# A change to a kernel

A Trainium2 kernel in raw Bass for eight cores. Each change is traced through the code before it is run; then its result is given, and at the end why.

## The inputs

From the reference program:

~~~python
kernel_name = 'mk_decoder_postln_d1_seqx_r8_95b9ea'
~~~

The reference program's inputs, by name, type and shape, before any split over the cores:

~~~text
x: float32 [16, 56, 256]
ctx_2048: float32 [16, 1500, 256]
mask_BxS2_ik0: int32 [16, 1500]
L0_attn_Wq: float32 [256, 256]
L0_attn_bq: float32 [256]
L0_attn_Wk: float32 [256, 128]
L0_attn_bk: float32 [128]
L0_attn_Wv: float32 [256, 128]
L0_attn_bv: float32 [128]
L0_attn_Wo: float32 [256, 256]
L0_attn_bo: float32 [256]
L0_attn_Wr: float32 [256, 16]
L0_attn_br: float32 [16]
L0_xattn_Wq: float32 [256, 256]
L0_xattn_bq: float32 [256]
L0_xattn_Wk: float32 [256, 256]
L0_xattn_bk: float32 [256]
L0_xattn_Wv: float32 [256, 256]
L0_xattn_bv: float32 [256]
L0_xattn_Wo: float32 [256, 256]
L0_xattn_bo: float32 [256]
L0_xattn_ln_gamma: float32 [256]
L0_xattn_ln_beta: float32 [256]
L0_xattn_residual_scale: float32 []
L0_ffn_weight_up: float32 [1024, 256]
L0_ffn_weight_down: float32 [256, 1024]
L0_ffn_norm_weight: float32 [256]
L0_ffn_gamma: float32 [256]
~~~

## The kernel

This version passes the check below. Parts that the changes do not touch are left out, as marked.

~~~python
from contextlib import ExitStack
import numpy as np
import concourse.bass as bass
from concourse import mybir
F32 = mybir.dt.float32
F32R = mybir.dt.float32r
BF16 = mybir.dt.bfloat16
I32 = mybir.dt.int32
ALU = mybir.AluOpType
ACT = mybir.ActivationFunctionType
AX = mybir.AxisListType
CORES = 8
BATCH, SEQ, D = 16, 56, 256
B = BATCH // CORES
CTX = 1500
NH, HD = 16, 16
NKV = 8
HID = 1024
SLOT = 64
KD = D // 128
HB = HID // 128
HG = 4
HN = HID // HG
CT = 125
NT = CTX // CT
NCH = 3
CH = CTX // NCH
TPC = NT // NCH
CHUNKS = B * NCH
PIECES = 2 + TPC
QUAD = 4 * SEQ
PAIR = 2 * SEQ
HQ = 2 * QUAD
RING = 4
PR = 5
CR = 3
CS = 4
WP = 4
HC = CH // 2
BEFORE = 23
LATE = (2, 2, 2, 2, 2, 1, 1, 1)
TWO_SLOTS = 10
SUMS_AT = 1
TERNARY_TILES = (3, 4, 5, 6, 7, 8, 9, 10)
FINISH_TILES = (14, 16)
LATE_ROWS_AT = 11
WARM_FIRST, WARM_OUT, WARM_NORM = 12, 3, 23
SCALE = float(HD) ** -0.5
CLIP = 50.0
EXP_MAX = float(np.exp(np.float64(CLIP)))
EXP_MIN = float(np.exp(np.float64(-CLIP)))
NEG = -1e30
MAGIC = 1.5 * 2.0 ** 23
QB = 127.0
# ... lines 55 to 57 left out
C_BV1, C_BQ2, C_BK2, C_BV2, C_BR, C_RS = 192, 194, 196, 198, 200, 201
C_HALF = 202
K_ALL = 204
W_QK, W_V, W_R, W_FIRST = 0, 384, 512, 544
def spread(ap, axis, n):
    ap = ap.unsqueeze(axis)
    shape = list(ap.shape)
    shape[axis] = n
    return ap.to_broadcast(shape)
def build(nc, x, xT, ctx_in, mask, w_first, w_o, w_q2, w_k2, w_v2, w_o2, w_up, w_down,
          rows_early, rows_late, consts, out):
    with ExitStack() as ctx:
        def sb(name, shape, dt=F32):
            return ctx.enter_context(nc.sbuf_tensor(name, shape, dt))
        def sem(name):
            return ctx.enter_context(nc.semaphore(name))
        SC = ctx.enter_context(nc.psum_tensor("SC", [128, 3, 2, 512], F32))
        A = [ctx.enter_context(nc.psum_tensor(f"A{i}", [128, 512], F32)) for i in range(2)]
        W = [SC[:, 2, i, :] for i in range(2)]
        ring = [W[0], W[1], A[0], A[1]]
        S = [SC[:, i // 2, i % 2, :] for i in range(4)]
        kc = sb("kc", [128, K_ALL])
        ident = kc[:, K_ID:K_ID + 128]
        d8 = kc[:, K_D8:K_D8 + 8]
        d2 = kc[:, C_HALF:C_HALF + 2]
        dj = kc[:, K_DJ:K_DJ + 2]
        dh = kc[0:SLOT, K_DH:K_DH + 16]
        rl = sb("rl", [128, R_LATE])
        sgam, lng_rs = (rl[:, r:r + D] for r in (R_FG, R_LNG))
        ones = sb("ones", [128, 128])
        warm_w = sb("warm_w", [128, 128], BF16)
        ones_b = sb("ones_b", [128, SLOT], BF16)
        half = sb("half", [128, 1])
        neg_half = sb("neg_half", [128, 1])
        neg_magic = sb("neg_magic", [128, 1])
        wo2 = sb("wo2", [128, KD, D])
        wk = [sb(f"wk_{s}", [128, KD, D], F32R) for s in ("hi", "lo")]
        wv = [sb(f"wv_{s}", [128, KD, D], F32R) for s in ("hi", "lo")]
# ... lines 96 to 105 left out
        rs2 = sb("rs2", [128, 1])
        mski = sb("mski", [CT, B * NT], I32)
        mscale = sb("mscale", [CT, B * NT])
        mbias = sb("mbias", [CT, B * NT])
        x1 = sb("x1", [128, D])
        x1b = sb("x1b", [128, D])
        q2 = sb("q2", [128, KD, 128])
        o2T = sb("o2T", [128, KD, 128])
        craw = sb("craw", [128, CR, 2, KD, HC])
        chi = sb("chi", [128, CS, 2, KD, HC], F32R)
        clo = sb("clo", [128, CS, 2, KD, HC], F32R)
        kst = [sb(f"kst{b}", [128, KD, CTX]) for b in range(B)]
        v2 = [sb(f"v2_{b}", [128, NT, NH // 2, 4, HD]) for b in range(B)]
        wk_raw, wv_raw = (sb(f"w{c}_raw", [128, KD * D])[:, :] for c in "kv")
        with ExitStack() as lent:
            def early(name, shape, dt=F32):
                return lent.enter_context(nc.sbuf_tensor(name, shape, dt))
# ... lines 123 to 132 left out
            qT = early("qT", [128, 2, 128])
            pe = early("pe", [128, 2 * NKV * SLOT])
            kbd = early("kbd", [128, 2, NKV * SEQ])
            vbd = early("vbd", [128, 2, NKV, 32])
            pT = early("pT", [128, NKV, 128])
            oT = rcos[:, 0:D].rearrange("p (k n) -> p k n", k=KD)
            y1 = qk[:, 0:D]
            x1T = qkr[:, 0:D].rearrange("p (k n) -> p k n", k=KD)
            er = early("er", [SLOT, SLOT])
            sg = [early(f"sg{i}", [SLOT, SEQ + 4]) for i in range(3)]
            m8 = early("m8", [SLOT, 8])
            negm = early("negm", [SLOT, SEQ], BF16)
            drop = early("drop", [SLOT, NH, SEQ], BF16)
            st_max = early("st_max", [128, NH])
            st_sum = early("st_sum", [128, NH])
            st_rec = early("st_rec", [128, NH])
            stats1 = early("stats1", [128, 6])
            mv1 = early("mv1", [128, 2])
            eps1 = early("eps1", [128, 1])
            rstd1 = early("rstd1", [128, 1])
        pe4 = pe[:, :].rearrange("p (g j k) -> p g j k", g=NKV, j=2)[:, :, :, 0:SEQ]
        pe3 = pe[:, :].rearrange("p (h k) -> p h k", k=SLOT)[:, :, 0:SEQ]
        qbd = [sb(f"qbd{b}", [128, KD, 2, SEQ]) for b in range(B)]
        P = [sb(f"P{i}", [CT, 2 * HQ]) for i in range(PR)]
        swapped = sb("swapped", [128, KD, SEQ])
        rec = sb("rec", [128, KD, SEQ])
        num = sb("num", [128, KD, SEQ])
        small = sb("small", [128, 36])
        stats2, mv2, stats3, mv3, stats4, mv4 = (
            small[:, o:o + n] for o, n in ((0, 6), (6, 2), (8, 6), (14, 2), (16, 6), (22, 2)))
        eps, eps3, rstd, rstd3, root, scale3 = (small[:, 24 + i:25 + i] for i in range(6))
        umax, least, unit, quant, s5 = (small[:, 30 + i:31 + i] for i in range(5))
        rows = craw[:, 0, :, :, :].rearrange("p h k n -> p (h k n)")
        dl, x2 = (rows[:, D * i:D * i + D] for i in range(2))
        rows_2 = craw[:, 1, :, :, :].rearrange("p h k n -> p (h k n)")
        xn, ffn, y3 = (rows_2[:, D * i:D * i + D] for i in range(3))
        th = up_raw[:, 0:HID]
        xqT = sb("xqT", [128, KD, 128], BF16)
        hT = [c[:, 0:2, :, :, :].rearrange("p c h k n -> p (c h k n)")[:, 0:HID].rearrange("p (k n) -> p k n", k=HB)
              for c in (chi, clo)]
        turned = [A[0], A[1], W[0], S[0]]
        const_in = sem("const_in")
        xT_in = sem("xT_in")
        w1_in = sem("w1_in")
        w1_rest_in = sem("w1_rest_in")
        re_in = sem("re_in")
        re_late_in = sem("re_late_in")
        x_in = sem("x_in")
        wk_in = sem("wk_in")
        wv_in = sem("wv_in")
        c0_in = [sem(f"c0_in{i}") for i in range(2)]
        c_in = [sem(f"c_in{i}") for i in range(CR)]
# ... lines 185 to 256 left out
        p2_exp = sem("p2_exp")
        p2_clip = sem("p2_clip")
        pv_done = sem("pv_done")
        den_steps = sem("den_steps")
        num_steps = sem("num_steps")
        o2_ready = sem("o2_ready")
# ... lines 263 to 281 left out
        VALUES = range(2, PIECES)
        ORDER = [(n, r) for n in range(CHUNKS) for r in (*VALUES, 0, 1)]
        RINGS = [i % RING for i in range(BEFORE)] + [(3, 0, 1)[i % 3] for i in range(len(ORDER) - BEFORE)]
        def column(p):
            r, rg = divmod(p, 4)
            return 4 * (rg % 2) + 2 * (rg // 2) + r
        def slot_of(t):
            return t % 2 if t < TWO_SLOTS else (t - TWO_SLOTS + 2) % 3
        def use_before(t):
            return max((j for j in range(t) if slot_of(j) == slot_of(t)), default=None)
        def ahead(t):
            return min(t + (2 if t < TWO_SLOTS - 2 else 3), B * NT)
        def between(t):
            return BEFORE + sum(LATE[:t]), BEFORE + sum(LATE[:t + 1])
        def chunk_in(n):
            return c_in[n % CR], 16 * (n // CR + (n % CR > 0))
        def low_count(n, h):
            return h + 1 if n == 0 else n + 2
        def bank_of(i):
            return ring[RINGS[i]]
        def last_piece(ring_bank, end):
            return max((j for j in range(end) if RINGS[j] == ring_bank), default=None)
        def k_count(i):
            return sum(r < 2 for _, r in ORDER[:i + 1])
        def v_count(i):
            return sum(r >= 2 for _, r in ORDER[:i + 1])
        def hT_group(part, g):
            n = HB // HG
            return hT[part][:, n * g:n * g + n, :].rearrange("p k n -> p (k n)")
        SUMS_NEXT = min(i for i in range(between(SUMS_AT)[1], len(ORDER)) if RINGS[i] == 3)
        def steps_with(t, tiles):
            return [step for step, tile in enumerate(tiles) if tile == t]
        def ternary_part(i, part):
            n = KD * HID // WP
            return (up_raw, down_raw)[i], slice(n * part, n * part + n)
        def at(n, r):
            return ORDER.index((n, r))
        def chunk_end(n):
            return max(at(n, r) for r in range(PIECES)) + 1
        block = ctx.enter_context(nc.Block())
        @block.sync
        def _(sp):
            def chunk(n):
                if n >= CR:
                    sp.wait_ge(clo_ready, low_count(n - CR, 1))
                sp.dma_start(craw[:, n % CR, :, :, :], ctx_in[n, :, :, :, :]).then_inc(c_in[n % CR], 16)
# ... lines 328 to 331 left out
            sp.dma_start(w1[:, :, W_QK:W_V], w_first[:, :, W_QK:W_V]).then_inc(w1_in, 16)
            sp.dma_start(kc[:, :], consts).then_inc(const_in, 16)
            sp.dma_start(re[:, R_BQK:R_BO1], rows_early[R_BQK:R_BO1].partition_broadcast(128)).then_inc(re_in, 16)
            sp.dma_start(w1[:, :, W_V:W_FIRST], w_first[:, :, W_V:W_FIRST]).then_inc(w1_rest_in, 16)
# ... lines 336 to 347 left out
            chunk(5)
            sp.dma_start(wo2[:, :, :], w_o2).then_inc(wo2_in, 16)
            sp.dma_start(rl[:, :], rows_late.partition_broadcast(128)).then_inc(rl_in, 16)
            sp.wait_ge(y3_ready, 1)
# ... lines 352 to 354 left out
        def _(te):
# ... lines 356 to 429 left out
            def masks():
                te.wait_ge(drop_ready, 1)
                for j in range(2):
                    for b in range(B):
                        rows_b = slice(32 * b, 32 * b + 32)
                        mm = te.matmul(S[j][SLOT * b:SLOT * b + SLOT, 0:NKV * SEQ], ones_b[rows_b, :],
                                       drop[rows_b, NKV * j:NKV * j + NKV, :], start=False, stop=True)
                    mm.then_inc(s1_ready, 1)
            products = ((0, 0), (1, 0), (0, 1))
            def bank_free(ring_bank, end=len(ORDER)):
                before = last_piece(ring_bank, end)
                if before is not None:
                    if ORDER[before][1] < 2:
                        te.wait_ge(k_ready, k_count(before))
                    else:
                        te.wait_ge(v_ready, v_count(before))
            def product(i, s):
                n, r = ORDER[i]
                bank = bank_of(i)
                wi, ci = products[s]
                half = (r - 2) // 2 if r >= 2 else 1
                if s == 0:
                    bank_free(RINGS[i], i)
                    if i == SUMS_NEXT:
                        te.wait_ge(w_means, 1)
                    if n == 0:
                        te.wait_ge(chi0_ready, half + 1)
                    else:
                        te.wait_ge(chi_ready, n)
                if n == 0 and r in (0, 2) and s < 2:
                    te.wait_ge((whi_ready, wlo_ready)[s], 2 - r // 2)
                if ci == 1:
                    te.wait_ge(clo_ready, low_count(n, half))
                c = (chi, clo)[ci]
                for k in range(KD):
                    first, last = s == 0 and k == 0, s == 2 and k == KD - 1
                    if r < 2:
                        mm = te.matmul(bank[:, 0:CH].rearrange("p (h n) -> p h n", h=2),
                                       wk[wi][:, k, 128 * r:128 * r + 128],
                                       c[:, n % CS, :, k, :], start=first, stop=last)
                    else:
                        at_half = CT * (r % 2)
                        mm = te.matmul(bank[0:CT, 0:D], c[:, n % CS, half, k, at_half:at_half + CT],
                                       wv[wi][:, k, :], start=first, stop=last)
                if s == 2:
                    mm.then_inc(piece_ready, 1)
            def parts(first, last, steps):
                for s in steps:
                    for i in range(first, last):
                        product(i, s)
            def pieces(first, last):
                for i in range(first, last):
                    parts(i, i + 1, range(3))
            def scores(u):
                if u < B * NT:
                    b, i = divmod(u, NT)
                    if i % TPC == 0:
                        te.wait_ge(k_ready, max(k_count(at(b * NCH + i // TPC, r)) for r in range(2)))
                    if i == 0:
                        te.wait_ge(qbd_ready, b + 1)
                    if use_before(u) is not None:
                        te.wait_ge(p2_exp, use_before(u) + 1)
                    if u == TWO_SLOTS:
                        bank_free(0)
                        bank_free(1)
                if u > 0:
                    te.wait_ge(s2_ready, u)
                for r in range(KD):
                    for rg in range(4):
                        t = u - rg // 2
                        if 0 <= t < B * NT:
                            b, i = divmod(t, NT)
                            rows_g = slice(32 * rg, 32 * rg + 32)
                            c = QUAD * (rg // 2) + PAIR * r
                            mm = te.matmul(SC[0:CT, slot_of(t), rg % 2, c:c + PAIR],
                                           kst[b][rows_g, r, CT * i:CT * i + CT], qbd[b][rows_g, r, :, :],
                                           start=rg < 2 and r == 0, stop=rg >= 2 and r == KD - 1)
                mm.then_inc(s2_ready, 1)
            def weigh(t):
                b, i = divmod(t, NT)
                te.wait_ge(p2_clip, t + 1)
                if i == 0:
                    te.wait_ge(set_den, b + 1)
                    bank_free(RING - B + b)
                if i % TPC == 0:
                    te.wait_ge(v_ready, max(v_count(at(b * NCH + i // TPC, r)) for r in range(2, PIECES)))
                for k in range(KD):
                    for e in range(2):
                        for g in range(4):
                            p = 4 * k + g
                            c = PAIR * column(p) + SEQ * e
                            mm = te.matmul(A[b][32 * g:32 * g + 32, SEQ * (2 * k + e):SEQ * (2 * k + e) + SEQ],
                                           v2[b][0:CT, i, p, 2 * e:2 * e + 2, :], P[t % PR][:, c:c + SEQ],
                                           start=i == 0 and k == e == 0, stop=i == NT - 1 and k == e == 1)
                mm.then_inc(pv_done, 1)
            def out_bias():
                te.wait_ge(rl_in, 16)
                te.wait_ge(wo2_in, 16)
                te.wait_ge(num_steps, 2)
                te.matmul(A[0][:, 0:D], ones[0:1, :], rl[0:1, R_BO2:R_BO2 + D], start=True, stop=False)
            def out_project():
                te.wait_ge(o2_ready, B)
                for k in range(KD):
                    mm = te.matmul(A[0][:, 0:D], o2T[:, k, :], wo2[:, k, :], start=False, stop=k == KD - 1)
                mm.then_inc(d3_ready, 1)
            def keep_warm(bank, n):
                for _ in range(n):
                    te.matmul(bank[:, 0:512], warm_w[:, :], spread(warm_w[:, :], 1, 4), start=True, stop=True)
            te.wait_ge(set_warm, 1)
            keep_warm(S[0], WARM_FIRST)
            parts(0, 4, range(3))
            stage1(0)
            stage1(1)
            stage1(2)
            parts(4, 6, range(3))
            stage1(3)
            parts(6, 10, range(2))
            masks()
            parts(6, 10, (2,))
            pieces(10, 12)
            parts(12, 16, range(2))
            stage1(4)
            parts(12, 16, (2,))
            stage1(5)
            pieces(16, 17)
            stage1(6)
# ... lines 556 to 561 left out
            scores(1)
            for t in range(B * NT):
                if t < len(LATE):
                    pieces(*between(t))
                for u in range(ahead(t - 1) + 1 if t else 2, ahead(t) + 1):
                    scores(u)
                weigh(t)
# ... lines 569 to 573 left out
            out_bias()
            keep_warm(SC[:, 1, 0, :], WARM_OUT)
            out_project()
            keep_warm(SC[:, 1, 0, :], WARM_NORM)
            te.wait_ge(w_ternary, 2 * WP)
            te.wait_ge(xq_ready, 1)
# ... lines 580 to 587 left out
            def turn(g):
                te.wait_ge(h_ready, g + 1)
                for k in range(HN // 128):
                    mm = te.transpose(turned[g][:, 128 * k:128 * k + 128], th[:, HN * g + 128 * k:HN * g + 128 * k + 128],
                                      ident)
                mm.then_inc(hT_ready, 1)
            def down(g, part):
                te.wait_ge((hThi_ready, hTlo_ready)[part], g + 1)
                for k in range(HB // HG * g, HB // HG * (g + 1)):
                    mm = te.matmul(W[1][:, 0:D], hT[part][:, k, :], wdn[:, k, :],
                                   start=part == 0 and k == 0, stop=part == 1 and k == HB - 1)
                return mm
            for g in range(HG - 1):
# ... lines 601 to 609 left out
        def _(se):
            def split_weights(i):
                hi, r, arrived = ((wv[0], wv_raw, wv_in), (wk[0], wk_raw, wk_in))[i]
                se.wait_ge(arrived, 16)
                se.copy(hi[:, :, :].rearrange("p k n -> p (k n)"), r).then_inc(whi_ready, 1)
            def take_piece(i):
                n, r = ORDER[i]
                b, c = divmod(n, NCH)
                bank = bank_of(i)
                se.wait_ge(piece_ready, i + 1)
                if r < 2:
                    se.activation(kst[b][:, r, CH * c:CH * c + CH], bank[:, 0:CH], ACT.Identity,
                                  bias=kc[:, C_BK2 + r:C_BK2 + r + 1]).then_inc(k_ready, 1)
                else:
                    se.copy(v2[b][0:CT, TPC * c + r - 2, :, 0:4:3, :],
                            bank[0:CT, 0:D].rearrange("p (g e d) -> p g e d", e=2, d=HD)).then_inc(v_ready, 1)
            def take_pieces(first, last):
                for i in range(first, last):
                    take_piece(i)
            def split_high(n):
                arrived, count = chunk_in(n)
                se.wait_ge(arrived, count)
                if n >= CS:
                    se.wait_ge(piece_ready, chunk_end(n - CS))
                se.copy(chi[:, n % CS, :, :, :], craw[:, n % CR, :, :, :]).then_inc(chi_ready, 1)
            def magnitudes(part):
                n = KD * HID // WP
                cols = slice(n * part, n * part + n)
                se.wait_ge(up_in, 16)
                se.activation(wup[:, :, :].rearrange("p k n -> p (k n)")[:, cols], up_raw[:, cols], ACT.Abs,
                              accum_out=wsum[:, 0, part:part + 1]).then_inc(w_abs, 1)
            def self_exponentials(j):
                se.wait_ge(s1_sub, j + 1)
                se.activation(pe4[:, :, j, :], pe4[:, :, j, :], ACT.Exp, scale=SCALE).then_inc(p1_exp, 1)
            def exponentials(t):
                se.wait_ge(s2_ready, t + 2)
                if t >= PR:
                    se.wait_ge(pv_done, t - PR + 1)
                se.activation(P[t % PR][:, :].rearrange("p (a n) -> p a n", a=2), SC[0:CT, slot_of(t), :, 0:HQ], ACT.Exp,
                              bias=mbias[:, t:t + 1], scale=mscale[:, t:t + 1]).then_inc(p2_exp, 1)
            split_weights(0)
            take_pieces(0, 4)
            se.wait_ge(set_cols, 2)
            se.wait_ge(route_ready, 1)
            se.activation(er[:, :], S[1][0:SLOT, 0:SLOT], ACT.Exp, bias=nbr[0:SLOT, :], scale=-1.0).then_inc(er_ready, 1)
            split_weights(1)
            se.wait_ge(qT_ready, 1)
            se.copy(qT[:, :, :].rearrange("p j n -> p (j n)"), S[0][:, 0:256]).then_inc(qT_copied, 1)
            split_high(1)
            take_pieces(4, 6)
            split_high(2)
            take_pieces(6, 8)
            self_exponentials(0)
            take_pieces(8, 10)
            self_exponentials(1)
            take_pieces(10, 11)
            split_high(3)
            take_pieces(11, 12)
            for part in range(2):
                magnitudes(part)
            se.wait_ge(pT_ready, 1)
            se.copy(pT[:, 0:4, :].rearrange("p g n -> p (g n)"), S[0]).then_inc(pTa_copied, 1)
            take_pieces(12, 16)
            se.wait_ge(oT_ready, 1)
            for j in range(2):
                se.activation(oT[:, j, :], S[0][:, 128 * j:128 * j + 128], ACT.Identity,
                              bias=kc[:, C_BV1 + j:C_BV1 + j + 1]).then_inc(oT_copied, 1)
            take_pieces(16, 17)
            split_high(4)
            take_pieces(17, 18)
            magnitudes(2)
            take_pieces(18, 20)
            se.wait_ge(x1T_ready, 1)
            se.copy(x1T[:, :, :].rearrange("p j n -> p (j n)"), S[2][:, 0:256]).then_inc(x1T_copied, 1)
            take_pieces(20, 22)
            se.wait_ge(q2_ready, 1)
            for r in range(KD):
                se.activation(q2[:, r, :], S[3][:, 128 * r:128 * r + 128], ACT.Identity,
                              bias=kc[:, C_BQ2 + r:C_BQ2 + r + 1]).then_inc(q2_copied, 1)
            magnitudes(3)
            take_pieces(22, BEFORE)
            se.wait_ge(set_mask, 2)
            for t in range(B * NT):
                exponentials(t)
                if t < len(LATE):
                    take_pieces(*between(t))
                if t == 1:
                    split_high(5)
            se.wait_ge(xqT_ready, 1)
            se.activation(xqT[:, 0, :], W[0][:, 0:128], ACT.Identity, bias=neg_magic[:, :]).then_inc(xqT_copied[0], 1)
            se.wait_ge(s5_ready, 1)
            for g in range(HG):
                se.wait_ge(up_ready, g + 1)
                se.activation(th[:, HN * g:HN * g + HN], S[g][:, 0:HN], ACT.Tanh, scale=s5).then_inc(tanh_ready, 1)
            for g in range(HG):
                se.wait_ge(hT_ready, g + 1)
                se.copy(hT_group(0, g), turned[g][:, 0:HN]).then_inc(hThi_ready, 1)
            se.wait_ge(y3_ready, 1)
            se.dma_start(out[1, :, :], y3[SLOT:SLOT + SEQ, :]).then_inc(y_out, 16)
        @block.gpsimd
        def _(ge):
            ge.memset(ones[:, :], 1.0).then_inc(set_ones, 1)
            ge.memset(ones_b[:, :], 1.0).then_inc(set_ones, 1)
            ge.memset(neg_half[:, :], -0.5).then_inc(set_ones, 1)
            ge.memset(neg_magic[:, :], -MAGIC).then_inc(set_ones, 1)
            ge.memset(half[:, :], 0.5).then_inc(set_ones, 1)
            ge.memset(v2[0][:, :, :, 1:3, :], 1.0).then_inc(set_den, 1)
            ge.wait_ge(x_in, 16)
            ge.wait_ge(re_late_in, 16)
            ge.wait_ge(s1_sub, 2)
            ge.tensor_tensor(xb[:, :], xt[:, :], re[:, R_BO1:R_BO1 + D], ALU.add).then_inc(xb_ready, 1)
            ge.wait_ge(set_ones, 3)
            ge.wait_ge(y1_eps, 1)
            ge.tensor_tensor(rstd1[:, :], eps1[:, :], neg_half[:, :], ALU.pow).then_inc(y1_rstd, 1)
            ge.wait_ge(qbd_ready, 2)
            ge.memset(v2[1][:, :, :, 1:3, :], 1.0).then_inc(set_den, 1)
            for o, of, power, s in ((rstd, eps, neg_half, 1), (root, eps, half, 2), (scale3, eps, neg_half, 2),
                                    (rstd3, eps3, neg_half, 3), (rstd, eps, neg_half, 4)):
# ... lines 728 to 730 left out
        def _(ve):
            heads = "p (h d) -> p h d"
            def first_high(h):
                ve.wait_ge(c0_in[h], 16)
                ve.tensor_copy(chi[:, 0, h, :, :], craw[:, 0, h, :, :]).then_inc(chi0_ready, 1)
            def first_low(h):
                ve.wait_ge(chi0_ready, h + 1)
                ve.tensor_tensor(clo[:, 0, h, :, :], craw[:, 0, h, :, :], chi[:, 0, h, :, :].bitcast(F32),
                                 ALU.subtract).then_inc(clo_ready, 1)
            def split_low(n):
                ve.wait_ge(chi_ready, n)
                if n >= CS:
                    ve.wait_ge(piece_ready, chunk_end(n - CS))
                ve.tensor_tensor(clo[:, n % CS, :, :, :], craw[:, n % CR, :, :, :],
                                 chi[:, n % CS, :, :, :].bitcast(F32), ALU.subtract).then_inc(clo_ready, 1)
            def weights_low(i):
                hi, lo, r = ((wv[0], wv[1], wv_raw), (wk[0], wk[1], wk_raw))[i]
                ve.wait_ge(whi_ready, i + 1)
                ve.tensor_tensor(lo[:, :, :].rearrange("p k n -> p (k n)"), r,
                                 hi[:, :, :].rearrange("p k n -> p (k n)").bitcast(F32), ALU.subtract)\
                  .then_inc(wlo_ready, 1)
            def down_magnitudes(part):
                ve.wait_ge(down_in, 16)
                _, cols = ternary_part(1, part)
                ve.tensor_reduce(wsum[:, 1, part:part + 1], down_raw[:, cols], AX.X, ALU.add,
                                 apply_absolute_value=True).then_inc(w_abs, 1)
            sig = [0]
            def sig_step(ins):
                sig[0] += 1
                ins.then_inc(sig_steps, 1)
            def sig_wait():
                ve.wait_ge(sig_steps, sig[0])
            def route(part):
                if part == 0:
                    ve.wait_ge(er_ready, 1)
                    sig_step(ve.tensor_scalar(er[:, :], er[:, :], 1.0, None, ALU.add))
                    sig_wait()
                    sig_step(ve.reciprocal(sg[0][:, 0:SEQ], er[:, 0:SEQ]))
                elif part <= 4:
                    now, nxt = sg[0 if part == 1 else 1 + part % 2], sg[1 + (part - 1) % 2]
                    sig_wait()
                    sig_step(ve.max(m8[:, :], now[:, :]))
                    sig_wait()
                    sig_step(ve.match_replace(nxt[:, :], m8[:, :], now[:, :], -1.0))
                else:
                    sig_wait()
                    ve.tensor_scalar(negm[:, :], sg[2][:, 0:SEQ], 0.0, NEG, ALU.is_ge, ALU.mult).then_inc(negm_ready, 1)
            def ternary(step):
                i, part = divmod(step, WP)
                r, cols = ternary_part(i, part)
                o = (wup, wdn)[i][:, :, :].rearrange("p k n -> p (k n)")[:, cols]
                below = o if i == 0 else o.bitcast(F32)
                if step == 0:
                    ve.wait_ge(w_bounds, 2)
                ve.tensor_scalar(o, r[:, cols], wneg[:, i:i + 1], None, ALU.is_lt).then_inc(w_below, 1)
                ve.wait_ge(w_below, step + 1)
                ve.scalar_tensor_tensor(o, r[:, cols], wpos[:, i:i + 1], below, ALU.is_gt, ALU.subtract)\
                  .then_inc(w_ternary, 1)
            def queries(b):
                src = q2[:, :, SLOT * b:SLOT * b + SEQ]
                ve.wait_ge(q2_copied, KD)
                ve.tensor_tensor(qbd[b][:, :, :, :], spread(src, 2, 2), spread(spread(d2, 1, KD), 3, SEQ), ALU.mult)\
                  .then_inc(qbd_ready, 1)
            ve.memset(warm_w[:, :], 1.0).then_inc(set_warm, 1)
            ve.memset(pe[:, :], 0.0).then_inc(set_zero, 1)
            ve.memset(o2T[:, :, :], 0.0).then_inc(set_zero, 1)
            ve.memset(sg[0][:, SEQ:SEQ + 4], 2.0).then_inc(set_zero, 1)
            first_high(0)
# ... lines 799 to 802 left out
            ve.wait_ge(const_in, 16)
            ve.tensor_scalar(nbr[:, :], kc[:, C_BR:C_BR + 1], -1.0, None, ALU.mult).then_inc(set_cols, 1)
            ve.tensor_scalar(rs[:, :], kc[:, C_RS:C_RS + 1], 0.0, 0.3, ALU.max, ALU.min).then_inc(set_cols, 1)
            ve.wait_ge(re_in, 16)
            ve.wait_ge(qk_ready, 1)
            ve.tensor_tensor(qk[:, :], S[2][:, 0:384], re[:, R_BQK:R_BQK + 384], ALU.add).then_inc(qk_biased, 1)
            q3, r3 = (a[:, :].rearrange(heads, d=HD) for a in (qk, qkr))
            ve.wait_ge(qk_biased, 1)
# ... lines 811 to 816 left out
            ve.wait_ge(rope_sin, 2)
            ve.tensor_tensor(qkr[:, :], qkr[:, :], rcos[:, :], ALU.add).then_inc(roped, 1)
            route(0)
            ve.wait_ge(kT_ready, 1)
            for b in range(B):
                ve.tensor_tensor(kbd[:, b, :].rearrange("p (g k) -> p g k", g=NKV),
                                 spread(S[1][:, SLOT * b:SLOT * b + SEQ], 1, NKV), spread(d8, 2, SEQ), ALU.mult)\
                  .then_inc(kbd_ready, 1)
            weights_low(1)
# ... lines 826 to 828 left out
            ve.wait_ge(negm_ready, 1)
            ve.tensor_tensor(drop[:, :, :], spread(negm[:, :], 1, NH), spread(dh, 2, SEQ), ALU.mult)\
              .then_inc(drop_ready, 1)
            split_low(1)
            ve.wait_ge(v1_ready, 1)
            for b in range(B):
                ve.tensor_tensor(vbd[:, b, :, :].rearrange("p g (j d) -> p g j d", j=2),
                                 spread(S[3][:, 128 + 128 * b:256 + 128 * b].rearrange("p (g d) -> p g d", d=HD), 2, 2),
                                 spread(spread(dj, 2, HD), 1, NKV), ALU.mult).then_inc(vbd_ready, 1)
            for j in range(2):
                ve.wait_ge(s1_ready, j + 1)
                s3 = S[j][:, 0:NKV * SEQ].rearrange("p (g k) -> p g k", g=NKV)
                ve.tensor_reduce(st_max[:, 8 * j:8 * j + 8], s3, AX.X, ALU.max).then_inc(s1_max, 1)
                ve.wait_ge(s1_max, j + 1)
                ve.tensor_tensor(pe4[:, :, j, :], s3, spread(st_max[:, 8 * j:8 * j + 8], 2, SEQ), ALU.subtract)\
                  .then_inc(s1_sub, 1)
            ve.wait_ge(mask_in, 16)
            ve.tensor_scalar(mbias[:, :], mski[:, :], 0.5, None, ALU.is_gt).then_inc(set_mask, 1)
            ve.wait_ge(set_mask, 1)
            ve.tensor_scalar(mscale[:, :], mbias[:, :], SCALE, None, ALU.mult).then_inc(mask_read, 1)
            ve.wait_ge(mask_read, 1)
            ve.tensor_scalar(mbias[:, :], mbias[:, :], CLIP, -CLIP, ALU.mult, ALU.add).then_inc(set_mask, 1)
            ve.wait_ge(p1_exp, 2)
            ve.tensor_reduce(st_sum[:, :], pe3, AX.X, ALU.add).then_inc(p1_sum, 1)
            ve.wait_ge(p1_sum, 1)
            ve.reciprocal(st_rec[:, :], st_sum[:, :]).then_inc(p1_rec, 1)
            ve.wait_ge(p1_rec, 1)
            ve.tensor_tensor(pe3, pe3, spread(st_rec[:, :], 2, SEQ), ALU.mult).then_inc(p1_norm, 1)
            split_low(2)
            ve.wait_ge(pT_ready, 2)
# ... lines 859 to 861 left out
            ve.wait_ge(xb_ready, 1)
            ve.tensor_tensor(y1, S[1][:, 0:D], xb[:, :], ALU.add).then_inc(y1_ready, 1)
            ve.wait_ge(y1_ready, 1)
            ve.bn_stats(stats1[:, :], y1).then_inc(y1_stats, 1)
            ve.wait_ge(y1_stats, 1)
            ve.bn_aggr(mv1[:, :], stats1[:, :]).then_inc(y1_aggr, 1)
            ve.wait_ge(y1_aggr, 1)
            ve.tensor_scalar(eps1[:, :], mv1[:, 1:2], 1e-5, None, ALU.add).then_inc(y1_eps, 1)
            ve.wait_ge(y1_rstd, 1)
            ve.tensor_scalar(x1[:, :], y1, mv1[:, 0:1], rstd1[:, :], ALU.subtract, ALU.mult).then_inc(y1_normed, 1)
# ... lines 872 to 876 left out
            def late_rows():
                ve.wait_ge(rl_in, 16)
                ve.wait_ge(set_cols, 2)
                ve.tensor_scalar(lng_rs, lng_rs, rs[:, :], None, ALU.mult).then_inc(gain_ready, 1)
                ve.tensor_tensor(rs2[:, :], rs[:, :], rs[:, :], ALU.mult).then_inc(gain_ready, 1)
                ve.wait_ge(y1_normed, 1)
                ve.tensor_tensor(x1b[:, :], x1[:, :], rl[:, R_LNB:R_LNB + D], ALU.add).then_inc(x1b_ready, 1)
            def finish(b, part):
                blocks = A[b][:, 0:2 * PAIR].rearrange("p (k e q) -> p e k q", k=KD, e=2)
                low, high = (kc[:, C_HALF + e:C_HALF + e + 1] for e in range(2))
                if part == 0:
                    ve.wait_ge(pv_done, NT * (b + 1))
                    ve.tensor_scalar(swapped[:, :, :], blocks[:, 1], low, None, ALU.mult).then_inc(den_steps, 1)
                    ve.wait_ge(den_steps, 4 * b + 1)
                    ve.scalar_tensor_tensor(swapped[:, :, :], blocks[:, 0], high, swapped[:, :, :],
                                            ALU.mult, ALU.add).then_inc(den_steps, 1)
                    ve.wait_ge(den_steps, 4 * b + 2)
                    ve.stream_shuffle(rec[:, :, :], swapped[:, :, :], [(i + HD) % 32 for i in range(32)])\
                      .then_inc(den_steps, 1)
                    ve.tensor_scalar(num[:, :, :], blocks[:, 0], low, None, ALU.mult).then_inc(num_steps, 1)
                else:
                    ve.wait_ge(den_steps, 4 * b + 3)
                    ve.reciprocal(rec[:, :, :], rec[:, :, :]).then_inc(den_steps, 1)
                    ve.wait_ge(num_steps, 3 * b + 1)
                    ve.scalar_tensor_tensor(num[:, :, :], blocks[:, 1], high, num[:, :, :], ALU.mult, ALU.add)\
                      .then_inc(num_steps, 1)
                    ve.wait_ge(den_steps, 4 * b + 4)
                    ve.wait_ge(num_steps, 3 * b + 2)
                    ve.tensor_tensor(num[:, :, :], num[:, :, :], rec[:, :, :], ALU.mult).then_inc(num_steps, 1)
                    ve.wait_ge(num_steps, 3 * b + 3)
                    ve.tensor_tensor(o2T[:, :, SLOT * b:SLOT * b + SEQ], num[:, :, :],
                                     spread(kc[:, C_BV2:C_BV2 + KD], 2, SEQ), ALU.add).then_inc(o2_ready, 1)
            for t in range(B * NT):
                b, i = divmod(t, NT)
                ve.wait_ge(p2_exp, t + 1)
                ve.tensor_scalar(P[t % PR][:, :], P[t % PR][:, :], EXP_MAX, EXP_MIN, ALU.min, ALU.max).then_inc(p2_clip, 1)
                if t == 0:
                    for part in range(2, WP):
                        down_magnitudes(part)
                if t == 1:
                    split_low(5)
                if t == SUMS_AT + 1:
                    ve.wait_ge(w_sums, 1)
                    ve.tensor_reduce(wscale[:, :], A[1][:, 0:2 * WP].rearrange("p (i w) -> p i w", w=WP), AX.X, ALU.add)\
                      .then_inc(w_means, 1)
                    ve.wait_ge(w_means, 1)
                    ve.tensor_scalar(wscale[:, :], wscale[:, :], 1.0 / (D * HID), 1e-8, ALU.mult, ALU.max)\
                      .then_inc(w_means, 1)
                    ve.wait_ge(w_means, 2)
                    ve.tensor_scalar(wpos[:, :], wscale[:, :], 0.5, None, ALU.mult).then_inc(w_bounds, 1)
                    ve.tensor_scalar(wneg[:, :], wscale[:, :], -0.5, None, ALU.mult).then_inc(w_bounds, 1)
                if t == LATE_ROWS_AT:
                    late_rows()
                    ve.tensor_scalar(sgam, sgam, wscale[:, 1:2], None, ALU.mult)\
                      .then_inc(sgam_ready, 1)
                for step in steps_with(t, TERNARY_TILES):
                    ternary(step)
                for part in steps_with(t, FINISH_TILES):
                    finish(0, part)
            for part in range(2):
                finish(1, part)
            steps = [0]
            def step(ins):
                steps[0] += 1
                ins.then_inc(t_steps, 1)
            def wait_steps():
                ve.wait_ge(t_steps, steps[0])
            ve.wait_ge(gain_ready, 2)
            ve.wait_ge(x1b_ready, 1)
            ve.wait_ge(d3_ready, 1)
            step(ve.bn_stats(stats2, A[0][:, 0:D]))
            wait_steps()
            step(ve.bn_aggr(mv2, stats2))
            wait_steps()
            ve.tensor_scalar(eps, mv2[:, 1:2], rs2[:, :], 1e-5, ALU.mult, ALU.add).then_inc(eps_ready, 1)
            step(ve.scalar_tensor_tensor(dl, A[0][:, 0:D], mv2[:, 0:1], lng_rs, ALU.subtract, ALU.mult))
            wait_steps()
            ve.wait_ge(pow_done, 1)
            step(ve.scalar_tensor_tensor(x2, dl, rstd, x1b[:, :], ALU.mult, ALU.add))
            wait_steps()
            step(ve.bn_stats(stats3, x2))
            wait_steps()
            step(ve.bn_aggr(mv3, stats3))
            wait_steps()
            mean, var = mv3[:, 0:1], mv3[:, 1:2]
            ve.tensor_scalar(eps, var, 1.0 + 1e-6, 1e-11, ALU.mult, ALU.add).then_inc(eps_ready, 1)
            step(ve.scalar_tensor_tensor(xn, x2, mean, rl[:, R_NW:R_NW + D], ALU.subtract, ALU.mult))
            ve.tensor_scalar(eps3, var, 1e-5, None, ALU.add).then_inc(eps_ready, 1)
            wait_steps()
            step(ve.tensor_reduce(umax, xn, AX.X, ALU.max, apply_absolute_value=True))
            ve.wait_ge(pow_done, 2)
            step(ve.tensor_scalar(least, root, 1e-8, None, ALU.mult))
            wait_steps()
            step(ve.tensor_scalar(unit, umax, least, 1.0 / QB, ALU.max, ALU.mult))
            wait_steps()
            step(ve.reciprocal(quant, unit))
            wait_steps()
            ve.tensor_scalar(xn, xn, quant, MAGIC, ALU.mult, ALU.add).then_inc(xq_ready, 1)
            ve.wait_ge(sgam_ready, 1)
            ve.wait_ge(w_bounds, 2)
            ve.wait_ge(pow_done, 3)
            ve.tensor_scalar(s5, unit, scale3, wpos[:, 0:1], ALU.mult, ALU.mult).then_inc(s5_ready, 1)
            ve.wait_ge(xqT_ready, 2)
            ve.tensor_scalar(xqT[:, 1, :], W[1][:, 0:128], -MAGIC, None, ALU.add).then_inc(xqT_copied[1], 1)
            ve.wait_ge(pow_done, 4)
            ve.tensor_scalar(x2, x2, mean, rstd3, ALU.subtract, ALU.mult).then_inc(x2_kept, 1)
            for g in range(HG):
                ve.wait_ge(tanh_ready, g + 1)
                units = th[:, HN * g:HN * g + HN]
                ve.scalar_tensor_tensor(units, units, 1.0, S[g][:, 0:HN], ALU.add, ALU.mult).then_inc(h_ready, 1)
            for g in range(HG):
                ve.wait_ge(hThi_ready, g + 1)
# ... lines 989 to 994 left out
            ve.wait_ge(y3_steps, 1)
            ve.scalar_tensor_tensor(y3, x2, 2.0, ffn, ALU.mult, ALU.add).then_inc(y3_steps, 1)
            ve.wait_ge(y3_steps, 2)
            ve.bn_stats(stats4, y3).then_inc(y3_steps, 1)
            ve.wait_ge(y3_steps, 3)
            ve.bn_aggr(mv4, stats4).then_inc(y3_steps, 1)
            ve.wait_ge(y3_steps, 4)
            ve.tensor_scalar(eps, mv4[:, 1:2], 1e-5, None, ALU.add).then_inc(eps_ready, 1)
            ve.wait_ge(pow_done, 5)
            ve.tensor_scalar(y3, y3, mv4[:, 0:1], rstd, ALU.subtract, ALU.mult).then_inc(y3_ready, 1)
def kernel(**inputs):
# ... lines 1006 to 1008 left out
    def by_partition(w):
        return w.reshape(-1, 128, w.shape[1]).transpose(1, 0, 2)
    def flat(w):
        return by_partition(w).reshape(128, -1)
    order = np.concatenate([np.arange(HD) + HD * h for j in range(2) for h in range(j, NH, 2)])
    twice = np.concatenate([np.arange(HD) + HD * (h // 2) for h in range(NH)])
    w_r = np.zeros((D, 32), np.float32)
    w_r[:, :NH] = a["L0_attn_Wr"]
    p = np.arange(128)[:, None]
    consts = np.zeros((128, K_ALL), np.float32)
    consts[:, K_ID:K_ID + 128] = p == np.arange(128)
    consts[:, K_D8:K_D8 + 8] = p // HD == np.arange(8)
    consts[:, K_DJ:K_DJ + 2] = p // SLOT == np.arange(2)
    heads = np.concatenate([np.arange(j, NH, 2) for j in range(2)])
# ... lines 1023 to 1025 left out
    for b in range(B):
        r = slice(SLOT * b, SLOT * b + SEQ)
        consts[r, K_COS:K_COS + HD] = np.tile(np.cos(freqs), 2)
# ... lines 1029 to 1062 left out
    for core in range(CORES):
# ... lines 1064 to 1067 left out
    args = [nc.dram_tensor(f"in_{k}", feeds[0][f"in_{k}"].shape, mybir.dt.from_np(feeds[0][f"in_{k}"].dtype),
                           kind="ExternalInput").ap() for k in names]
    out = nc.dram_tensor("out", (B, SEQ, D), F32, kind="ExternalOutput").ap()
# ... lines 1071 to 1074 left out
~~~

## The check

Each version is built for the chip and then run in the instruction-level simulator with its race detector on. The run must end, and the outputs must be finite and agree with the reference within bounds. A version can fail by a data race, a semaphore race, a deadlock, NaN or inf, wrong values, a read of memory that it has not written, or a refusal by the build. The simulator fills memory that was never written with NaN and refuses most reads of bytes that still belong to an earlier tile.

## Change 1, to the kernel above

~~~diff
--- before.py
+++ after.py
@@ -157,6 +157,7 @@
         swapped = sb("swapped", [128, KD, SEQ])
         rec = sb("rec", [128, KD, SEQ])
         num = sb("num", [128, KD, SEQ])
+        num_high = sb("num_high", [128, KD, SEQ])
         small = sb("small", [128, 36])
         stats2, mv2, stats3, mv3, stats4, mv4 = (
             small[:, o:o + n] for o, n in ((0, 6), (6, 2), (8, 6), (14, 2), (16, 6), (22, 2)))
@@ -507,28 +508,35 @@
                 mm.then_inc(s2_ready, 1)
             def weigh(t):
                 b, i = divmod(t, NT)
+                last = t == B * NT - 1
                 te.wait_ge(p2_clip, t + 1)
                 if i == 0:
                     te.wait_ge(set_den, b + 1)
                     bank_free(RING - B + b)
                 if i % TPC == 0:
                     te.wait_ge(v_ready, max(v_count(at(b * NCH + i // TPC, r)) for r in range(2, PIECES)))
-                for k in range(KD):
-                    for e in range(2):
-                        for g in range(4):
-                            p = 4 * k + g
-                            c = PAIR * column(p) + SEQ * e
-                            mm = te.matmul(A[b][32 * g:32 * g + 32, SEQ * (2 * k + e):SEQ * (2 * k + e) + SEQ],
-                                           v2[b][0:CT, i, p, 2 * e:2 * e + 2, :], P[t % PR][:, c:c + SEQ],
-                                           start=i == 0 and k == e == 0, stop=i == NT - 1 and k == e == 1)
+                for groups in ((0, 2), (1, 3)) if last else ((0, 1, 2, 3),):
+                    if last and groups[0] == 1:
+                        te.wait_ge(p2_clip, t + 2)
+                    for k in range(KD):
+                        for e in range(2):
+                            for g in groups:
+                                p = 4 * k + g
+                                c = PAIR * column(p) + SEQ * e
+                                mm = te.matmul(A[b][32 * g:32 * g + 32, SEQ * (2 * k + e):SEQ * (2 * k + e) + SEQ],
+                                               v2[b][0:CT, i, p, 2 * e:2 * e + 2, :], P[t % PR][:, c:c + SEQ],
+                                               start=i == 0 and k == e == 0, stop=i == NT - 1 and k == e == 1)
                 mm.then_inc(pv_done, 1)
             def out_bias():
                 te.wait_ge(rl_in, 16)
                 te.wait_ge(wo2_in, 16)
                 te.wait_ge(num_steps, 2)
                 te.matmul(A[0][:, 0:D], ones[0:1, :], rl[0:1, R_BO2:R_BO2 + D], start=True, stop=False)
+                for k in range(KD):
+                    te.matmul(A[0][:, 0:D], spread(kc[:, C_BV2 + k], 1, 128), wo2[:, k, :], start=False, stop=False)
             def out_project():
-                te.wait_ge(o2_ready, B)
+                te.wait_ge(num_steps, 3)
+                te.wait_ge(o2_ready, 1)
                 for k in range(KD):
                     mm = te.matmul(A[0][:, 0:D], o2T[:, k, :], wo2[:, k, :], start=False, stop=k == KD - 1)
                 mm.then_inc(d3_ready, 1)
@@ -645,8 +653,10 @@
                 se.wait_ge(s2_ready, t + 2)
                 if t >= PR:
                     se.wait_ge(pv_done, t - PR + 1)
-                se.activation(P[t % PR][:, :].rearrange("p (a n) -> p a n", a=2), SC[0:CT, slot_of(t), :, 0:HQ], ACT.Exp,
-                              bias=mbias[:, t:t + 1], scale=mscale[:, t:t + 1]).then_inc(p2_exp, 1)
+                for a in range(2) if t == B * NT - 1 else (slice(0, 2),):
+                    se.activation(P[t % PR][:, :].rearrange("p (a n) -> p a n", a=2)[:, a, :],
+                                  SC[0:CT, slot_of(t), a, 0:HQ], ACT.Exp, bias=mbias[:, t:t + 1],
+                                  scale=mscale[:, t:t + 1]).then_inc(p2_exp, 1)
             split_weights(0)
             take_pieces(0, 4)
             se.wait_ge(set_cols, 2)
@@ -695,6 +705,12 @@
                     take_pieces(*between(t))
                 if t == 1:
                     split_high(5)
+            blocks = A[1][:, 0:2 * PAIR].rearrange("p (k e q) -> p e k q", k=KD, e=2)
+            se.wait_ge(den_steps, 6)
+            se.wait_ge(num_steps, 3)
+            for e, o in enumerate((num, num_high)):
+                se.activation(o[:, :, :], blocks[:, e], ACT.Identity, scale=kc[:, C_HALF + e:C_HALF + e + 1])\
+                  .then_inc(num_steps, 1)
             se.wait_ge(xqT_ready, 1)
             se.activation(xqT[:, 0, :], W[0][:, 0:128], ACT.Identity, bias=neg_magic[:, :]).then_inc(xqT_copied[0], 1)
             se.wait_ge(s5_ready, 1)
@@ -902,14 +918,14 @@
                       .then_inc(num_steps, 1)
                     ve.wait_ge(den_steps, 4 * b + 4)
                     ve.wait_ge(num_steps, 3 * b + 2)
-                    ve.tensor_tensor(num[:, :, :], num[:, :, :], rec[:, :, :], ALU.mult).then_inc(num_steps, 1)
-                    ve.wait_ge(num_steps, 3 * b + 3)
-                    ve.tensor_tensor(o2T[:, :, SLOT * b:SLOT * b + SEQ], num[:, :, :],
-                                     spread(kc[:, C_BV2:C_BV2 + KD], 2, SEQ), ALU.add).then_inc(o2_ready, 1)
+                    ve.tensor_tensor(o2T[:, :, SLOT * b:SLOT * b + SEQ], num[:, :, :], rec[:, :, :], ALU.mult)\
+                      .then_inc(num_steps, 1)
             for t in range(B * NT):
                 b, i = divmod(t, NT)
-                ve.wait_ge(p2_exp, t + 1)
-                ve.tensor_scalar(P[t % PR][:, :], P[t % PR][:, :], EXP_MAX, EXP_MIN, ALU.min, ALU.max).then_inc(p2_clip, 1)
+                for a in range(2) if t == B * NT - 1 else (slice(0, 2),):
+                    ve.wait_ge(p2_exp, t + 2 if a == 1 else t + 1)
+                    part = P[t % PR][:, :].rearrange("p (a n) -> p a n", a=2)[:, a, :]
+                    ve.tensor_scalar(part, part, EXP_MAX, EXP_MIN, ALU.min, ALU.max).then_inc(p2_clip, 1)
                 if t == 0:
                     for part in range(2, WP):
                         down_magnitudes(part)
@@ -933,8 +949,22 @@
                     ternary(step)
                 for part in steps_with(t, FINISH_TILES):
                     finish(0, part)
-            for part in range(2):
-                finish(1, part)
+            blocks = A[1][:, 0:2 * PAIR].rearrange("p (k e q) -> p e k q", k=KD, e=2)
+            low, high = (kc[:, C_HALF + e:C_HALF + e + 1] for e in range(2))
+            ve.wait_ge(pv_done, B * NT)
+            ve.tensor_scalar(swapped[:, :, :], blocks[:, 1], low, None, ALU.mult).then_inc(den_steps, 1)
+            ve.wait_ge(den_steps, 5)
+            ve.scalar_tensor_tensor(swapped[:, :, :], blocks[:, 0], high, swapped[:, :, :], ALU.mult, ALU.add)\
+              .then_inc(den_steps, 1)
+            ve.wait_ge(den_steps, 6)
+            ve.stream_shuffle(rec[:, :, :], swapped[:, :, :], [(i + HD) % 32 for i in range(32)]).then_inc(den_steps, 1)
+            ve.wait_ge(den_steps, 7)
+            ve.reciprocal(rec[:, :, :], rec[:, :, :]).then_inc(den_steps, 1)
+            ve.wait_ge(num_steps, 5)
+            ve.tensor_tensor(num[:, :, :], num[:, :, :], num_high[:, :, :], ALU.add).then_inc(num_steps, 1)
+            ve.wait_ge(den_steps, 8)
+            ve.wait_ge(num_steps, 6)
+            ve.tensor_tensor(o2T[:, :, SLOT:SLOT + SEQ], num[:, :, :], rec[:, :, :], ALU.mult).then_inc(o2_ready, 1)
             steps = [0]
             def step(ins):
                 steps[0] += 1
~~~

### Trace

1. The hunks, in order.
- `num_high` is a new SBUF tensor `[128, KD, SEQ]` in F32, 448 bytes per partition.
- `weigh`: the last tile (t = 23) is split into groups (0, 2) and (1, 3), with a second wait on `p2_clip`. Bank A[1], tile P[3].
- `out_bias`: two more matmuls into A[0], with a broadcast column of `kc` as stationary operand.
- `out_project`: waits become `num_steps` 3 and `o2_ready` 1.
- `exponentials`: t = 23 is split per bank of `SC`, giving two increments of `p2_exp`.
- ScalarE tail: two activations from A[1] into `num` and `num_high`, each incrementing `num_steps`.
- `finish`: the product goes straight into `o2T` with a `num_steps` increment; the bias add and the wait on `3 * b + 3` go.
- Clip loop: t = 23 is split in halves.
- VectorE tail: `finish(1, part)` is written out, with the numerator taken from ScalarE.

2. Last tile, halves. Does each group read only clipped columns? NT = 12, B = 2, so t = 23 and i = 11. `column(p)` = 4·(g % 2) + 2·(g // 2) + k. For g = 0, 2 the columns are 0, 1, 2, 3, covering elements 0 to 4·112 = 448. For g = 1, 3 they are 4 to 7, covering 448 to 896. HQ = 2·4·56 = 448, so half a = 0 is exactly the first group's input. The split agrees with the `rearrange("p (a n) -> p a n", a=2)` boundaries.

3. Counts of the split. For t = 0, a middle t = 12 and t = 22, there is one exponential and one clip, giving `p2_exp` and `p2_clip` values 1, 13 and 23. At t = 23 the exponentials give 24 and 25. VectorE waits for `t + 1` = 24 at a = 0 and `t + 2` = 25 at a = 1, and its clips give 24 and 25. The comparison `slice(0, 2) == 1` is false, so ordinary tiles wait for t + 1. TensorE waits for 24, then `te.wait_ge(p2_clip, t + 2)` = 25. No printed wait on `p2_exp` for slot reuse exceeds 23, since `scores` takes it only for u < 24.

4. Shapes of the split. With a an integer, P gives [125, 448] and `SC[0:CT, slot_of(t), a, 0:HQ]` gives [125, 448]; with a slice both are [125, 2, 448]. Slot of 23 is (23 − 10 + 2) % 3 = 0. `s2_ready` must reach 25, which is `scores(24)`, so both banks are finished before either half is read. No later score write exists.

5. Accumulation of tile 23. `start` is false because i = 11. Groups 0 to 3 write separate 32-partition quadrants, and each column range receives one addition as in earlier tiles. Could `pv_done` 24 fire before the first group's writes land? The increment sits on the final matmul of groups (1, 3), and the Trainium skill's page "TensorE: Matmul & The Clock Gate" says matmuls start and end in program order. The reader of A[1] is therefore behind all sixteen.

6. `finish(0, ...)`. At t = 14, `den_steps` reaches 3 and `num_steps` 1. At t = 16 the reciprocal gives `den_steps` 4 and the numerator gives `num_steps` 2. After waits for 4 and 2, the multiply writes `o2T[:, :, 0:56]` and gives `num_steps` 3. `num` and `rec` are both complete by then. Increment 3 follows increment 2 through a wait, so `te.wait_ge(num_steps, 2)` has one producer.

7. The removed wait on `num_steps` 3. `rec` is read by the batch 0 multiply and rewritten by the tail's `stream_shuffle`, on the same engine. Is the rewrite ordered? VectorE is strict FIFO by the Trainium skill's PSUM page. The chain is also closed across engines: after the multiply come the clip of t = 17, `weigh(17)` and finally `ve.wait_ge(pv_done, B * NT)`. The earlier program had the same relation on `num`, read by the `o2T` add and rewritten for batch 1 behind only `pv_done`. This is a write after a read, not the stale-read case that page family warns about.

8. ScalarE tail. The writer of A[1] is TensorE; ScalarE waits `den_steps` 6. The tail increments are 5 (`blocks[:, 1]` read), 6 (`blocks[:, 0]` read, after a wait for 5). Do the two engines touch A[1] together, a bank collision? VectorE's two reads of A[1] are exactly increments 5 and 6; after that it uses `swapped`, `rec`, `num` and `num_high`, all in SBUF. ScalarE starts after 6, so the bank has one user.

9. `num` rewritten by ScalarE. Its last batch 0 reader is the multiply with increment 3. `se.wait_ge(num_steps, 3)` orders the overwrite. The two activations then give 4 and 5, and VectorE waits for 5 before adding both, giving 6. It waits for 6 and `den_steps` 8 before the last product. No increment from one engine can take the place of the other's. `num_high` has its first write in the second activation, before increment 5.

10. Operands of the activations. `blocks[:, e]` is [128, 2, 56] with element steps 112 and 1, partitions only in dim 0. Columns `SEQ * (2k + e)` match `(k e q)`. `scale` is a [128, 1] pointer, as `scale=s5` is for Tanh, which also omits bias. e = 0 is scaled by C_HALF + 0 and e = 1 by C_HALF + 1, the `low` and `high` of `finish`. The sum equals the former numerator.

11. Could the tail cycle? TensorE finishes `weigh(23)` without needing the tail; VectorE gives `den_steps` 6; ScalarE has passed `exponentials(23)` and gives `num_steps` 5; VectorE gives `o2_ready` 1; TensorE goes on. `xqT_ready` on ScalarE comes later in all of them. Each wait has an earlier producer.

12. `out_project`. It reads both halves of `o2T`. The first half is covered by `num_steps` 3, the second by the only `o2_ready` increment. Padding columns keep the early memset, which both waits follow on VectorE. A later write of A[1] in `turn(1)` follows `num_steps` 5 through `o2_ready`.

13. Bias through TensorE. Formerly bv2[p, k] was added to o2T, then multiplied by `wo2`. Now the column `kc[:, C_BV2 + k]` is broadcast to 128 output rows and multiplied by `wo2[:, k, :]`, giving the same sum over p and k for each row. Padding rows gain a finite bias, and the printed output store takes `SLOT:SLOT + SEQ` only. The first matmul has `start=True` over all 128 rows and 256 columns of A[0]; the next four accumulate. `keep_warm` in between writes SC slot 1, a different bank, whose last exponential (t = 21) is behind `p2_clip`.

14. Is that stationary operand legal? `kc[:, C]` drops to one dim, `unsqueeze(1)` gives [128, 1], `to_broadcast` gives [128, 128] with step 0. It is SBUF, F32 like `wo2`, starting at partition 0. The Trainium skill does not state a ban on a zero step here; `keep_warm` has a zero-step moving operand only. `kc` has landed for TensorE through `drop_ready`, which VectorE gives after `const_in`.

15. A[0] reuse: reads of A[0] by batch 0 end at `num_steps` 2, whose instruction also follows `den_steps` 3, so `out_bias` writes behind all of them.

16. Weighing. No count, bank or value fault follows from the printed lines. The riskiest new access is ScalarE's read of A[1] beside VectorE's, with the overwrite of `num`; `se.wait_ge(den_steps, 6)` and `se.wait_ge(num_steps, 3)` close it. A small risk stays on the zero-step stationary operand. The forecast is that the version passes.

Verdict before the run: it passes the check (chance of passing: 88 in 100).

### Result

The version passed the check. It also gave the right result on a Trainium2 chip.

## Why change 1 passed

A near version failed with a data race:

~~~text
PsumBankConflict: PSUM bank conflict (core 0): DVE READ(A1) and the earlier Activation READ(A1) both use PSUM bank 7, partitions 0-31, and nothing orders them: the earlier instruction is Activation instruction #84 and engine DVE is only synchronized with Activation instructions through #83.
Prior Instruction I-1441 : ACT Activation out=[dt.float32@num_set:[[112, 128], [1, 112]]] in=[dt.float32@A1_set:[[512, 128], [112, 2], [1, 56]], 0, dt.float32@kc_set+202:[[204, 128], [1, 1]], 0] func=ActivationFunctionType.Identity  update:S[num_steps]++1
[cut]
~~~

From that version to this one:

~~~diff
--- before.py
+++ after.py
@@ -158,4 +158,5 @@
         rec = sb("rec", [128, KD, SEQ])
         num = sb("num", [128, KD, SEQ])
+        num_high = sb("num_high", [128, KD, SEQ])
         small = sb("small", [128, 36])
         stats2, mv2, stats3, mv3, stats4, mv4 = (
@@ -706,9 +707,9 @@
                     split_high(5)
             blocks = A[1][:, 0:2 * PAIR].rearrange("p (k e q) -> p e k q", k=KD, e=2)
-            low = kc[:, C_HALF:C_HALF + 1]
-            se.wait_ge(pv_done, B * NT)
+            se.wait_ge(den_steps, 6)
             se.wait_ge(num_steps, 3)
-            se.activation(swapped[:, :, :], blocks[:, 1], ACT.Identity, scale=low).then_inc(den_steps, 1)
-            se.activation(num[:, :, :], blocks[:, 0], ACT.Identity, scale=low).then_inc(num_steps, 1)
+            for e, o in enumerate((num, num_high)):
+                se.activation(o[:, :, :], blocks[:, e], ACT.Identity, scale=kc[:, C_HALF + e:C_HALF + e + 1])\
+                  .then_inc(num_steps, 1)
             se.wait_ge(xqT_ready, 1)
             se.activation(xqT[:, 0, :], W[0][:, 0:128], ACT.Identity, bias=neg_magic[:, :]).then_inc(xqT_copied[0], 1)
@@ -951,4 +952,6 @@
             blocks = A[1][:, 0:2 * PAIR].rearrange("p (k e q) -> p e k q", k=KD, e=2)
             low, high = (kc[:, C_HALF + e:C_HALF + e + 1] for e in range(2))
+            ve.wait_ge(pv_done, B * NT)
+            ve.tensor_scalar(swapped[:, :, :], blocks[:, 1], low, None, ALU.mult).then_inc(den_steps, 1)
             ve.wait_ge(den_steps, 5)
             ve.scalar_tensor_tensor(swapped[:, :, :], blocks[:, 0], high, swapped[:, :, :], ALU.mult, ALU.add)\
@@ -958,8 +961,8 @@
             ve.wait_ge(den_steps, 7)
             ve.reciprocal(rec[:, :, :], rec[:, :, :]).then_inc(den_steps, 1)
-            ve.wait_ge(num_steps, 4)
-            ve.scalar_tensor_tensor(num[:, :, :], blocks[:, 1], high, num[:, :, :], ALU.mult, ALU.add).then_inc(num_steps, 1)
+            ve.wait_ge(num_steps, 5)
+            ve.tensor_tensor(num[:, :, :], num[:, :, :], num_high[:, :, :], ALU.add).then_inc(num_steps, 1)
             ve.wait_ge(den_steps, 8)
-            ve.wait_ge(num_steps, 5)
+            ve.wait_ge(num_steps, 6)
             ve.tensor_tensor(o2T[:, :, SLOT:SLOT + SEQ], num[:, :, :], rec[:, :, :], ALU.mult).then_inc(o2_ready, 1)
             steps = [0]
~~~

The easiest place to break was the bank of A[1], now read by two engines in the tail. VectorE reads `blocks[:, 1]` and `blocks[:, 0]` to build `swapped`, giving `den_steps` 5 and 6. ScalarE reads both blocks for `num` and `num_high` only after `se.wait_ge(den_steps, 6)`. VectorE then adds two SBUF tensors, so it does not return to A[1] for the numerator.

In the near version ScalarE made `swapped` (`den_steps` 5) and then `num` from A[1], with nothing between them. VectorE waited for `den_steps` 5 only and read `blocks[:, 0]`. That covers ScalarE instruction #83 but not #84, the I-1441 that updates `num_steps`. The message says exactly this: VectorE is synchronized "only ... through #83". The printed part does not show the VectorE instruction, but it is likely that `scalar_tensor_tensor`: the later A[1] read waited for `num_steps` 4, which covers #84.

The rule is in the message and in the Trainium skill's PSUM page: two engines may not use one bank and quadrant at once, even if both only read.

The overwrite of `num` is held by `se.wait_ge(num_steps, 3)`, and VectorE's add by `ve.wait_ge(num_steps, 5)`.

The trace in hindsight. The forecast was right. Step 8 decided it, with step 9 for `num`. One step has false words: step 7 says `num` was rewritten "behind only `pv_done`". In the old `finish(1, 0)` it also followed waits for `den_steps` 5 and 6. Step 7 also calls the reuse of `rec` "closed across engines", and it is: the clip of t = 17 comes after the batch 0 multiply on VectorE, `weigh(17)` waits for that clip, and the tail waits for `pv_done`. That step therefore rests on the awaited increments, each on a VectorE instruction after the multiply or behind one, and not on VectorE running in order alone. The pass agrees with this, and one right result on the chip agrees without proving the ordering. The doubt in step 14 about the zero-step stationary operand is settled: the build took it and the chip's result was right.

To carry over. When PSUM evacuation is shared between ScalarE and VectorE, list every read of the bank on both engines and check that the awaited count covers the last read of the other engine, not just the one that produced the needed data.
